# A change to a kernel

A Trainium2 kernel in raw Bass. Each change is traced through the code before it is run; then its result is given, and at the end why.

## The inputs

From the reference program:

~~~python
kernel_name = 'mk_conv_preact_d4_conv_nhwc64_r2_b68665'
~~~

The reference program's inputs, by name, type and shape:

~~~text
x: float32 [1, 256, 256, 32]
L0_conv_src_mask: int32 [1, 256]
L0_conv_norm_scale: float32 [32]
L0_conv_norm_bias: float32 [32]
L0_conv_Wl: float32 [32, 64]
L0_conv_bl: float32 [64]
L0_conv_Wr: float32 [32, 64]
L0_conv_br: float32 [64]
L0_conv_Wlg: float32 [32, 64]
L0_conv_blg: float32 [64]
L0_conv_Wrg: float32 [32, 64]
L0_conv_brg: float32 [64]
L0_conv_Wog: float32 [32, 64]
L0_conv_bog: float32 [64]
L0_conv_out_norm_scale: float32 [64]
L0_conv_out_norm_bias: float32 [64]
L0_conv_Wo: float32 [64, 32]
L0_conv_bo: float32 [32]
L1_conv_src_mask: int32 [1, 256]
L1_conv_norm_scale: float32 [32]
L1_conv_norm_bias: float32 [32]
L1_conv_Wl: float32 [32, 64]
L1_conv_bl: float32 [64]
L1_conv_Wr: float32 [32, 64]
L1_conv_br: float32 [64]
L1_conv_Wlg: float32 [32, 64]
L1_conv_blg: float32 [64]
L1_conv_Wrg: float32 [32, 64]
L1_conv_brg: float32 [64]
L1_conv_Wog: float32 [32, 64]
L1_conv_bog: float32 [64]
L1_conv_out_norm_scale: float32 [64]
L1_conv_out_norm_bias: float32 [64]
L1_conv_Wo: float32 [64, 32]
L1_conv_bo: float32 [32]
L2_conv_src_mask: int32 [1, 256]
L2_conv_norm_scale: float32 [32]
L2_conv_norm_bias: float32 [32]
L2_conv_Wl: float32 [32, 64]
L2_conv_bl: float32 [64]
L2_conv_Wr: float32 [32, 64]
L2_conv_br: float32 [64]
L2_conv_Wlg: float32 [32, 64]
L2_conv_blg: float32 [64]
L2_conv_Wrg: float32 [32, 64]
L2_conv_brg: float32 [64]
L2_conv_Wog: float32 [32, 64]
L2_conv_bog: float32 [64]
L2_conv_out_norm_scale: float32 [64]
L2_conv_out_norm_bias: float32 [64]
L2_conv_Wo: float32 [64, 32]
L2_conv_bo: float32 [32]
L3_conv_W_in: float32 [32, 128]
L3_conv_conv_w: float32 [64, 4]
L3_conv_conv_b: float32 [64]
L3_conv_W_x: float32 [64, 34]
L3_conv_W_dt: float32 [2, 64]
L3_conv_b_dt: float32 [64]
L3_conv_A_log: float32 [64, 16]
L3_conv_D_skip: float32 [64]
L3_conv_W_out: float32 [64, 32]
~~~

## The kernel

This version passes the check below. Parts that the changes do not touch are left out, as marked.

~~~python
from contextlib import ExitStack
import concourse.bass as bass
from concourse import mybir
P = 128
F32 = mybir.dt.float32
BF16 = mybir.dt.bfloat16
I32 = mybir.dt.int32
ALU = mybir.AluOpType
ACT = mybir.ActivationFunctionType
def mamba_layer(nc, shared, dt_dram, out):
    T, N = out.shape[2], out.shape[1]
    DM = 32
    D = 64
    TAPS = 4
# ... lines 15 to 19 left out
    W = 2 * HALF
    DG = 8
    S = 2 * DG
# ... lines 23 to 26 left out
        def sb(name, shape, dt=F32):
            return ctx.enter_context(nc.sbuf_tensor("m_" + name, shape, dt))
# ... lines 29 to 55 left out
        hs = sb("hs", [P, H_RING, W])
# ... lines 57 to 60 left out
        py = [ps(f"py{q}", [P, HALF]) for q in range(2)]
        zeroed, stat_done, avg_done, gn_log, gn_ready = (
            sem(n) for n in ("zeroed", "stat_done", "avg_done", "gn_log", "gn_ready"))
# ... lines 64 to 439 left out
ROWS = COLS = 256
C = 32
HID = 64
BAND = 4
TAPS_B = 2 * BAND + 1
UNIT = 512
HALFROWS = 32
UNITS = 16
LAYERS = 3
TRI_W = ("w_r", "w_rg", "w_l", "w_lg", "w_og")
DIAG = HALFROWS * TAPS_B
LROW = 15 * TAPS_B
HC = 4
WIN_B = P - 2 * BAND
# ... lines 454 to 459 stand in the diff
            return ctx.enter_context(nc.sbuf_tensor("t_" + name, shape, dt))
        def sem(name):
            return ctx.enter_context(nc.semaphore("t_" + name))
        xc = sb("xc", [P, 2 * HALFROWS * COLS + 2 * BAND])
        xn = shared.big
        rwin = shared.late[:, :].rearrange("p (s k) -> p s k", s=W_RING)
        vwin = sb("vwin", [P, W_RING, HC * COLS])
        lwin = sb("lwin", [P, W_RING, HC * LROW])
        tile = sb("tile", [P, T_RING, UNIT])
        gate = sb("gate", [P, G_RING, UNIT])
        sq = sb("sq", [P, SQ_RING, UNIT])
# ... lines 471 to 477 stand in the diff
        sel1, sel3 = sb("sel1", [P, 2, P]), sb("sel3", [P, 4, P])
        mats = {n: sb(n, [P, P]) for n in TRI_W}
# ... lines 480 to 505 stand in the diff
        BLOCKS1 = [list(range(8 * b, 8 * b + 8)) for b in range(4)]
        BLOCKS3 = [list(range(a, b)) for a, b in ((0, 8), (8, 14), (14, 22), (22, 28), (28, 32))]
# ... lines 508 to 510 left out
        TILES = 68
# ... lines 512 to 551 left out
        def bc1_bank(n):
# ... lines 553 to 560 stand in the diff
            tiles, gates, squares, blocks = 0, 0, 0, 0
            release = {}
            last_tile, last_gate = {}, {}
            stores, loads = [0] * T_RING, [0] * T_RING
            win_loads, win_stores = [0] * W_RING, [0] * W_RING
# ... lines 566 to 569 left out
            def take_tile(key):
                nonlocal tiles
                slot = tiles % T_RING
                tiles += 1
                at[key] = slot
                release[key] = last_tile.get(slot)
                last_tile[slot] = key
                return slot
# ... lines 578 to 588 left out
            for l in range(LAYERS):
                for b, what in ((0, "mean"), (1, "dev"), (3, "bias"), (2, "shift")):
                    fill(b, (l, what))
                for st in STEPS:
# ... lines 593 to 621 left out
                            take_gate((l, "sig", n, p))
# ... lines 623 to 629 stand in the diff
                        take_square((l, "sq1", n))
# ... lines 631 to 642 left out
                        use[l, "root3", b] = (blocks, at[l, "sq3", BLOCKS3[b][-1], 1] + 1)
# ... lines 644 to 658 stand in the diff
        use, at, release = numbering()
        last_chunk = TILES // 2 - 1
        full = [sem(f"full{i}") for i in range(8)]
        free = [sem(f"free{i}") for i in range(8)]
        tile_stored = [sem(f"tile_stored{i}") for i in range(T_RING)]
        tile_loaded = [sem(f"tile_loaded{i}") for i in range(T_RING)]
        win_loaded = [sem(f"win_loaded{i}") for i in range(W_RING)]
# ... lines 666 to 684 stand in the diff
                return
            l, kind, n, p = before
            if kind == "r":
# ... lines 688 to 690 left out
        with nc.Block() as block:
# ... lines 692 to 730 stand in the diff
                    for tt in (t - 1, t):
                        sp.wait_ge(free[band_bank(tt)], use[l, "band", tt])
                    if q < 32:
                        w_, hc = divmod(q, 16)
                        lo, hi = (0, P - BAND) if w_ == 0 else (BAND, P - BAND)
                        row = w_ * WIN_B
                        sp.dma_start(v_dram[row + lo:row + hi, HC * hc:HC * hc + HC, :].rearrange("j h k -> j (h k)"),
# ... lines 738 to 785 stand in the diff
                        sp.wait_ge(free[3], use[l - 1, "y2", 2 * UNITS - 1])
                    for dst, name in layer_loads:
                        sp.dma_start(dst[tuple(slice(None) for _ in dst.shape)], w[f"l{l}_{name}"]).then_inc(w_loaded, 16)
                    for s, st in enumerate(STEPS):
                        for n in STEPS[s + 1]["a3"] if s + 1 < len(STEPS) else ():
# ... lines 791 to 802 stand in the diff
                        if l == LAYERS - 1:
                            if s == 60:
                                t = TILES - 1
# ... lines 806 to 808 left out
                            for n in st["bc3"]:
                                store_x(n)
                                if n == 15:
                                    sp.wait_ge(x_stored[0], 16 * 4 * UNITS)
                                    hand_over(0, 64)
# ... lines 814 to 825 stand in the diff
                    if use[key] > 1:
                        pe.wait_ge(free[b], use[key] - 1)
                def prepare(l):
# ... lines 829 to 842 left out
                    nc.tensor.matmul(bank[2][:, 0:1], norm_w[:, :], gn_mean[:, :], start=True, stop=True).then_inc(full[2], 1)
                def left_side(l, part):
                    for w_ in range(2) if part == 0 else ():
# ... lines 846 to 855 stand in the diff
                        wait_bank(4 + w_, (l, "lvar", w_))
                        nc.tensor.matmul(bank[4 + w_][:, 0:DIAG], mean32[:, :], sd[:, w_, :], start=True, stop=True).then_inc(full[4 + w_], 1)
                    if part in (2, 3):
# ... lines 859 to 867 left out
                def turn_left(l, k):
                    if k == 0:
# ... lines 870 to 879 stand in the diff
                    pe.wait_ge(rstd_done, use[l, kind, b][0])
                    return rstd[:, use[l, kind, b][0] % 2, :], i
                def band(l, t):
                    q, j = divmod(t, 2)
# ... lines 884 to 902 stand in the diff
                        if g % 2 == 1:
                            m.then_inc(full[first + g // 2], 1)
# ... lines 905 to 911 stand in the diff
                def first_square(l, kind, b):
                    if use[l, kind, b][0] > 1:
                        pe.wait_ge(log_done, use[l, kind, b][0] - 1)
                pe.wait_ge(consts, 16 * len(const_loads))
                for l in range(LAYERS):
                    prepare(l)
                    pe.wait_ge(w_scaled, l + 1)
                    for st in STEPS:
# ... lines 920 to 933 left out
                        for n in st["v3"]:
# ... lines 935 to 937 left out
                            if n % 2 == 0:
                                pe.wait_ge(sq3_done, 4 * UNITS * l + 2 * n + 4)
                            for p in range(2):
                                cg = 64 * (i % 2) + 32 * p
# ... lines 942 to 955 stand in the diff
# ... lines 956 to 992 left out
            def _(a):
# ... lines 994 to 1001 left out
                def norm_root(l):
# ... lines 1003 to 1009 stand in the diff
                last_bc = {}
                for l in range(LAYERS):
                    for kind, bc, blocks, bc_bank in (("root1", "bc1", BLOCKS1, bc1_bank), ("root3", "bc3", BLOCKS3, bc3_bank)):
# ... lines 1013 to 1051 left out
                for l in range(LAYERS):
                    norm_root(l)
                    a.wait_ge(bias_done, l + 1)
                    for st in STEPS:
# ... lines 1056 to 1059 left out
                        for n in st["a1"]:
# ... lines 1061 to 1063 left out
                            nc.scalar.activation(xn_unit(n), bank[0][:, :], ACT.Identity, bias=norm_b[:, 0:1]).then_inc(free[0], 1)
                        for part in st["left"]:
                            left_side(l, part)
# ... lines 1067 to 1075 stand in the diff
                                q = at[l, "sq3", n, p]
# ... lines 1077 to 1079 left out
                            for p in range(2):
                                key = (l, "open", n, p)
# ... lines 1082 to 1084 left out
                        for n in st["gate1"]:
                            tables(SIGS)
                            for p in range(2):
# ... lines 1088 to 1090 left out
                                nc.scalar.activation(gate[:, at[key], :], bank[4 + p][:, :], ACT.Sigmoid, bias=bias[:, 3:4]).then_inc(free[4 + p], 1)
                        for n in st["y1"]:
                            a.wait_ge(full[2], use[l, "y1", n])
# ... lines 1094 to 1106 stand in the diff
                def prepare(l):
                    v.wait_ge(gn_mid, l + 1)
# ... lines 1109 to 1123 left out
                    nc.vector.tensor_scalar(norm_b[:, :], bank[2][:, 0:1], -1.0, None, ALU.mult).then_inc(free[2], 1)
                    v.wait_ge(free[2], use[l, "shift"])
# ... lines 1126 to 1132 stand in the diff
                    nc.vector.tensor_scalar(w_o[:, :], w_o[:, :], vec64[:, 5:6], None, ALU.mult).then_inc(w_scaled, 1)
                def left_side(l, part):
                    for w_ in range(2) if part == 1 else ():
                        v.wait_ge(lroot_done, 2 * l + w_ + 1)
                        nc.vector.tensor_tensor(xd[:, w_, :], xd[:, w_, :], sd[:, w_, :], ALU.mult).then_inc(lnorm_done, 1)
                    for p in range(2) if part in (2, 3) else ():
# ... lines 1139 to 1164 stand in the diff
                for l in range(LAYERS):
# ... lines 1166 to 1208 left out
            def _(g_):
# ... lines 1210 to 1212 left out
                            g_.wait_ge(tile_stored[slot], use[l, "stores", n][slot])
                def load_window(l, q):
# ... lines 1215 to 1222 left out
                    if q < 32:
                        w_, hc = divmod(q, 16)
                        row = w_ * WIN_B
                        g_.dma_start(rwin[:, slot, :], r_dram[row:row + P, HC * hc:HC * hc + HC, :].rearrange("j h k -> j (h k)")
# ... lines 1227 to 1240 stand in the diff
                    if q == 0:
                        g_.wait_ge(lc_loaded, 16 * LC_LOADS * (l + 1))
                        g_.wait_ge(consts, 16 * len(const_loads))
# ... lines 1244 to 1254 stand in the diff
                            q = at[l, "sq1", n]
                            g_.wait_ge(free[0], use[l, "c1", n])
# ... lines 1257 to 1259 left out
                        for n in st["bc3"]:
                            g_.wait_ge(free[bc3_bank(n)], use[l, "bc3", n])
                            nc.gpsimd.tensor_tensor(x_unit(n), x_unit(n), xn_unit(n), ALU.add).then_inc(x_done, 1)
# ... lines 1263 to 1270 stand in the diff
        return np.zeros(s, np.float32)
    def two_blocks(t):
        r, c = t.shape
# ... lines 1274 to 1285 stand in the diff
    var1, var3, sel1, sel3 = zeros(P, 2, 32), zeros(P, 4, 32), zeros(P, 2, P), zeros(P, 4, P)
    for g in range(4):
        p, half = divmod(g, 2)
        for v in range(2):
            var1[32 * g:32 * g + 32, v, 4 * v + g] = 1 / 32
            sel1[4 * v + g::32, v, 32 * g:32 * g + 32] = 1
# ... lines 1292 to 1298 stand in the diff
        o = f"l{layer}_"
        for dst, name in (("w_r", "Wr"), ("w_rg", "Wrg"), ("w_l", "Wl"), ("w_lg", "Wlg"), ("w_og", "Wog")):
# ... lines 1301 to 1303 left out
        a[o + "vec64"] = np.tile(np.stack([k(n) for n in (
            "bl", "br", "blg", "brg", "bog", "out_norm_scale", "out_norm_bias")], 1), (2, 1))
# ... lines 1306 to 1313 stand in the diff
    w_in, w_z, taps = zeros(P, P), zeros(P // 2, P), zeros(P, 2, P)
# ... lines 1315 to 1341 left out
class Shared:
    def __init__(self, nc, ctx):
        self.big = ctx.enter_context(nc.sbuf_tensor("big", [P, ROWS * COLS // 4], F32))
        self.late = ctx.enter_context(nc.sbuf_tensor("late", [P, 3 * HC * COLS], F32))
# ... lines 1346 to 1352 stand in the diff
                                   ("w_skip", P, (P,)), ("vecs", P, (2,)), ("a_log", P, (8,)), ("spread", P, (8, P)),
                                   ("gather", P, (8, HID))):
# ... lines 1355 to 1364 left out
def kernel(**inputs):
# ... lines 1366 to 1369 left out
    arrays = _layout({n: np.asarray(v) for n, v in inputs.items()})
# ... lines 1371 to 1377 stand in the diff
    out = nc.dram_tensor("out_cm", (C, COLS, ROWS), F32, kind="ExternalOutput").ap()
    dt_dram = nc.dram_tensor("dt_rows", (2, 2, 64, 2, 512), F32, kind="Internal").ap()
# ... lines 1380 to 1382 left out
~~~

## The check

Each version is built for the chip and then run in the instruction-level simulator with its race detector on. The run must end, and the outputs must be finite and agree with the reference within bounds. A version can fail by a data race, a semaphore race, a deadlock, NaN or inf, wrong values, a read of memory that it has not written, or a refusal by the build. The simulator fills memory that was never written with NaN and refuses most reads of bytes that still belong to an earlier tile. The race detector takes semaphore waits and drains, with what follows from them, as order. Queue order serves between TensorE's matmuls and transposes, except in the row-tile case below; on another engine it does not order a compute instruction's write after an earlier compute instruction's read, whatever the distance. It also counts as data races, when nothing orders them, two engines on one PSUM bank and 32-partition quadrant, reads included; two matmuls from different row tiles of one tiling mode into one bank and quadrant; and two Pool instructions in which different Q7 cores both read or both write the same 16 partitions, the cores being counted from each operand's start partition. A wait on an engine's compute instruction covers its earlier compute instructions. Most reads of SBUF or PSUM bytes last written under another tensor's name are refused, padding included.

## Change 1, to the kernel above

~~~diff
--- before.py
+++ after.py
@@ -454,6 +454,7 @@
 ROW_C = ROWS - 16
 def triangle_layers(nc, w, scratch, x3, shared):
     left_dram, corner_dram, r_dram, v_dram = scratch
+    LEFT = 2 * TAPS_B * HID
     T_RING, G_RING, SQ_RING, W_RING = 6, 4, 4, 3
     with ExitStack() as ctx:
         def sb(name, shape, dt=F32):
@@ -471,7 +472,8 @@
         rstd = sb("rstd", [P, 2, UNIT])
         lc = sb("lc", [P, 2, TAPS_B, HID])
         band_mask = sb("band_mask", [P, LROW])
-        ident = sb("ident", [P, P])
+        ident = sb("ident", [P, P + HID])
+        block_mask = sb("block_mask", [P, P])
         avg, center32, mean32, center64 = (sb(n, [P, P]) for n in ("avg", "center32", "mean32", "center64"))
         norm_w = sb("norm_w", [P, P])
         var1, var3 = sb("var1", [P, 2, 32]), sb("var3", [P, 4, 32])
@@ -480,26 +482,29 @@
         w_r, w_rg, w_l, w_lg, w_og = (mats[n] for n in TRI_W)
         w_o, w_ob = (sb(n, [P, 2 * C]) for n in ("w_o", "w_ob"))
         vec32, vec64, small = sb("vec32", [P, 3]), sb("vec64", [P, 7]), sb("small", [P, 14])
-        mask_rows, mask_k = sb("mask_rows", [P, 4, HALFROWS + 2 * BAND]), sb("mask_k", [P, COLS])
+        mask_k = sb("mask_k", [P, COLS])
         stats = shared.stats
         bias, mean_var, group_dev, eps = (small[:, a:b] for a, b in ((0, 5), (5, 7), (7, 9), (9, 11)))
         gn_scale, gn_mean, norm_b = (small[:, i:i + 1] for i in (11, 12, 13))
         bank = [ctx.enter_context(nc.psum_tensor(f"t_bank{i}", [P, UNIT], F32)) for i in range(8)]
         flat = rwin[:, :, :].rearrange("p s k -> p (s k)")
         xd, sd, sl = (flat[:, 2 * DIAG * i:2 * DIAG * (i + 1)].rearrange("p (w d) -> p w d", w=2) for i in range(3))
-        left = flat[:, 6 * DIAG:10 * DIAG].rearrange("p (q d) -> p q d", q=4)
-        mask_i = sq[:, 0, 0:4 * (HALFROWS + 2 * BAND)].bitcast(I32).rearrange("p (q r) -> p q r", q=4)
-        mask_ki = sq[:, 1, 0:COLS].bitcast(I32)
-        left_t = vwin[:, :, :].rearrange("p s k -> p (s k)")[:, 0:2 * TAPS_B * HID].rearrange(
-            "p (f d h) -> p f d h", f=2, d=TAPS_B)
-        zeros = xn[:, 0:1536]
+        left = flat[:, 6 * DIAG:10 * DIAG].rearrange("p (m d) -> p m d", d=TAPS_B)
+        mask_i = sq[:, 0:3, :].rearrange("p s k -> p (s k)")[:, 0:4 * DIAG].bitcast(I32).rearrange("p (m d) -> p m d", d=TAPS_B)
+        mask_ki = sq[:, 3, 0:COLS].bitcast(I32)
+        mask_rows = lwin[:, :, :].rearrange("p s k -> p (s k)")[:, 0:4 * DIAG].rearrange("p (m d) -> p m d", d=TAPS_B)
+        corner = norm_w[:, :].rearrange("p (i e) -> p i e", e=2 * HC)
+        left_t = vwin[:, :, :].rearrange("p s k -> p (s k)")[:, 0:2 * LEFT].rearrange(
+            "p (e d h) -> p e d h", e=2, d=2 * TAPS_B)
         def x_unit(n):
             o = BAND + n * UNIT
             return xc[:, o:o + UNIT]
         def xn_unit(n):
             return xn[:, n * UNIT:(n + 1) * UNIT]
-        def first_row(n, g):
-            return P * (n // UNITS) + HALFROWS * g + 2 * (n % UNITS)
+        def first_row(n, p):
+            return P * (n // UNITS) + HID * p + 4 * (n % UNITS)
+        def tile_rows(t, row):
+            return bass.AP(t.tensor, t.offset + row * HID * COLS, [[COLS, P], [2 * HID * COLS, 2], [1, COLS]])
         def pair(t, p):
             return t[2 * C * p:2 * C * p + 2 * C]
         A3 = list(range(2 * UNITS))
@@ -553,8 +558,6 @@
             return (7, 1 if n < 22 else 0)[n % 2]
         def bc3_bank(n):
             return (7, 3)[n % 2]
-        def chunk_dmas(q):
-            return 1 if q < 32 else 8
         def numbering():
             filled = [0] * 8
             use, at = {}, {}
@@ -623,7 +626,7 @@
                     for n in st["val1"]:
                         for p in range(2):
                             fill(2 + p, (l, "val", n, p))
-                            stores[take_tile((l, "r", n, p))] += 32
+                            stores[take_tile((l, "r", n, p))] += 16
                             use[l, "stored", n, p] = stores[at[l, "r", n, p]]
                         use[l, "stores", n] = tuple(stores)
                     for n in st["v1"]:
@@ -644,15 +647,15 @@
                 for n in A3:
                     for p in range(2):
                         key = (l, "v", n, p)
-                        loads[take_tile(key)] += 32
+                        loads[take_tile(key)] += 16
                         use[l, "loaded", n, p] = loads[at[key]]
                 for q in range(TILES // 2):
                     slot = chunks % W_RING
                     chunks += 1
                     at[l, "chunk", q] = slot
-                    win_loads[slot] += 16 * (1 if q < 32 else 12)
+                    win_loads[slot] += 16
                     use[l, "win", q] = win_loads[slot]
-                    win_stores[slot] += 16 * chunk_dmas(q)
+                    win_stores[slot] += 16
                     use[l, "out", q] = win_stores[slot]
                     use[l, "outs", q] = tuple(win_stores)
             return use, at, release
@@ -666,19 +669,19 @@
         win_stored = [sem(f"win_stored{i}") for i in range(W_RING)]
         x_loaded = [sem(f"x_loaded{i}") for i in range(4)]
         x_stored = [sem(f"x_stored{i}") for i in range(2)]
-        names = ("consts", "zeroed", "cleared", "w_loaded", "stat_done", "gn_rs", "gn_mid", "gn_out",
+        names = ("consts", "zeroed", "w_loaded", "stat_done", "gn_rs", "gn_mid", "gn_out",
                  "w_scaled", "mask_done", "bias_done", "sq1_done", "sq3_done", "var_done", "log_done", "rstd_done", "x_done",
-                 "lroot_done", "lnorm_done", "l_masked", "l_stored", "lc_loaded", "l_built")
-        (consts, zeroed, cleared, w_loaded, stat_done, gn_rs, gn_mid, gn_out,
+                 "lroot_done", "lnorm_done", "l_masked", "l_stored", "lc_loaded", "corner_loaded", "l_built")
+        (consts, zeroed, w_loaded, stat_done, gn_rs, gn_mid, gn_out,
          w_scaled, mask_done, bias_done, sq1_done, sq3_done, var_done, log_done, rstd_done, x_done,
-         lroot_done, lnorm_done, l_masked, l_stored, lc_loaded, l_built) = map(sem, names)
+         lroot_done, lnorm_done, l_masked, l_stored, lc_loaded, corner_loaded, l_built) = map(sem, names)
         const_loads = ((avg, "avg"), (center32, "center32"), (mean32, "mean32"), (center64, "center64"),
-                       (ident, "ident"), (band_mask, "band_mask"), (var1, "var1"), (var3, "var3"), (sel1, "sel1"), (sel3, "sel3"))
+                       (ident, "ident"), (block_mask, "block_mask"), (band_mask, "band_mask"), (var1, "var1"), (var3, "var3"), (sel1, "sel1"), (sel3, "sel3"))
         layer_loads = tuple((mats[n], n) for n in TRI_W) + (
             (w_o, "w_o"), (vec32, "vec32"), (vec64, "vec64"), (mask_i, "mask_rows"), (mask_ki, "mask_cols"))
         ALL_W = 16 * len(layer_loads)
-        L_STORES = 24
-        LC_LOADS = 18
+        L_STORES = LC_LOADS = 4
+        CORNER_LOADS = 8
         def tile_free(eng, key):
             before = release[key]
             if before is None:
@@ -692,39 +695,31 @@
             @block.sync
             def _(sp):
                 for part in range(4):
-                    w_, h = divmod(part, 2)
-                    for g in range(4):
-                        r0 = P * w_ + HALFROWS * g + 16 * h
-                        o = BAND + (w_ * HALFROWS + 16 * h) * COLS
-                        sp.dma_start(xc[C * g:C * g + C, o:o + 16 * COLS],
-                                     w["x_cm"][:, r0:r0 + 16, :].rearrange("c r k -> c (r k)")).then_inc(x_loaded[part], 16)
-                sp.wait_ge(zeroed, 1)
-                sp.dma_start(corner_dram.rearrange("p c h i -> p (c h i)"), zeros).then_inc(cleared, 16)
+                    o = 16 * COLS * part
+                    sp.dma_start(xc[:, BAND + o:BAND + o + 16 * COLS], w["x_cm"][:, o:o + 16 * COLS]).then_inc(x_loaded[part], 16)
                 def store_right(l, n):
                     for p in range(2):
                         sp.wait_ge(free[2 + p], use[l, "val", n, p])
                         slot = at[l, "r", n, p]
-                        for hs in range(2):
-                            row = first_row(n, 2 * p + (hs ^ n % 2))
-                            sp.dma_start(r_dram[row:row + 2, :, :].rearrange("r h k -> h r k"),
-                                         tile[HID * hs:HID * hs + HID, slot, :].rearrange("h (r k) -> h r k", r=2)
-                                         ).then_inc(tile_stored[slot], 16)
+                        sp.dma_start(tile_rows(r_dram, first_row(n, p)), tile[:, slot, :].rearrange("q (r k) -> q r k", r=2)
+                                     ).then_inc(tile_stored[slot], 16)
                 def out_stored(l, q):
                     for slot in range(W_RING):
                         sp.wait_ge(win_stored[slot], use[l, "outs", q][slot])
                 def load_out(l, n):
                     if n == 0:
                         out_stored(l, 15)
-                    if n == 14:
+                    if n == 15:
+                        out_stored(l, 31)
+                    if n == 29:
                         out_stored(l, last_chunk)
                     for p in range(2):
                         key = (l, "v", n, p)
                         slot = at[key]
                         tile_free(sp, key)
-                        for hs in range(2):
-                            row = first_row(n, 2 * p + (hs ^ p))
-                            sp.dma_start(tile[HID * hs:HID * hs + HID, slot, :].rearrange("h (r k) -> h r k", r=2),
-                                         v_dram[row:row + 2, :, :].rearrange("r h k -> h r k")).then_inc(tile_loaded[slot], 16)
+                        row = first_row(n, p)
+                        src = tile_rows(v_dram, row) if row < ROW_C + BAND else tile_rows(corner_dram, row - ROW_C)
+                        sp.dma_start(tile[:, slot, :].rearrange("q (r k) -> q r k", r=2), src).then_inc(tile_loaded[slot], 16)
                 def store_window(l, q):
                     slot = at[l, "chunk", q]
                     t = 2 * q + 1
@@ -738,48 +733,18 @@
                                      vwin[lo:hi, slot, :]).then_inc(win_stored[slot], 16)
                     else:
                         c0 = HC * (q - 32)
-                        for hg in range(8):
-                            sp.dma_start(v_dram[ROW_C + BAND:ROWS, 8 * hg + c0:8 * hg + c0 + HC, :].rearrange("j h k -> j (h k)"),
-                                         vwin[16 * hg + BAND:16 * hg + 16, slot, :]).then_inc(win_stored[slot], 16)
+                        sp.dma_start(bass.AP(corner_dram.tensor, corner_dram.offset + c0 * COLS,
+                                             [[8 * COLS, 8], [HID * COLS, 16], [1, HC * COLS]]), vwin[:, slot, :]).then_inc(win_stored[slot], 16)
                 def store_x(n):
                     sp.wait_ge(x_done, 2 * UNITS * (LAYERS - 1) + n + 1)
                     for g in range(4):
-                        row = first_row(n, g)
-                        sp.dma_start(x3[:, row:row + 2, :].rearrange("c r k -> c (r k)"),
-                                     x_unit(n)[C * g:C * g + C, :]).then_inc(x_stored[n // UNITS], 16)
+                        row = first_row(n, g // 2) + (g % 2 ^ n % 2)
+                        sp.dma_start(x3[:, row:row + 3:2, :],
+                                     x_unit(n)[C * g:C * g + C, :].rearrange("c (r k) -> c r k", r=2)).then_inc(x_stored[n // UNITS], 16)
                 def hand_over(lo, hi):
                     for g in range(COLS // HID):
                         sp.dma_start(shared.xm[C * g:C * g + C, lo:hi, :], x3[:, lo:hi, HID * g:HID * g + HID]
                                      ).then_inc(shared.x_in, 16)
-                def store_left(l, q):
-                    if q == 0:
-                        sp.wait_ge(free[1], use[l, "lt", 2])
-                    p, w_ = divmod(q, 2)
-                    for half in range(2):
-                        row = P * w_ + HID * p + HALFROWS * half
-                        for again in range(2):
-                            sp.dma_start(left_dram[row:row + HALFROWS, TAPS_B * again:TAPS_B * again + TAPS_B, :].rearrange(
-                                "j d h -> j (d h)"),
-                                left_t[HALFROWS * q:HALFROWS * q + HALFROWS, half, :, :].rearrange("p d h -> p (d h)")
-                            ).then_inc(l_stored, 16)
-                def store_corner(l, first):
-                    if l == 0:
-                        sp.wait_ge(cleared, 16)
-                    for hg in range(first, first + 4):
-                        o = 16 * hg * 1536 + hg * 24
-                        sp.dma_start(bass.AP(corner_dram.tensor, corner_dram.offset + o, [[192, 8], [1536 + 1, 16], [1, TAPS_B]]),
-                                     left[HID + 8 * hg:HID + 8 * hg + 8, 3, :].rearrange("p (r d) -> p r d", d=TAPS_B)[:, 16:32, :]
-                                     ).then_inc(l_stored, 16)
-                def load_left(l, first):
-                    if first == 0:
-                        sp.wait_ge(l_stored, 16 * L_STORES * (l + 1))
-                    for w_ in range(2):
-                        for t in range(first, first + 3):
-                            count = len(range(t, P, TAPS_B))
-                            o = ((w_ * WIN_B + t) * 2 * TAPS_B + (TAPS_B - t) % TAPS_B) * HID
-                            sp.dma_start(lc[t:P:TAPS_B, w_, :, :].rearrange("p d h -> p (d h)"),
-                                         bass.AP(left_dram.tensor, left_dram.offset + o,
-                                                 [[2 * TAPS_B * TAPS_B * HID, count], [1, TAPS_B * HID]])).then_inc(lc_loaded, 16)
                 for l in range(LAYERS):
                     if l > 0:
                         sp.wait_ge(full[3], use[l - 1, "y2", 2 * UNITS - 1])
@@ -791,12 +756,6 @@
                             load_out(l, n)
                         for n in st["val1"]:
                             store_right(l, n)
-                        if 17 <= s < 21:
-                            store_left(l, s - 17)
-                        if 21 <= s < 23:
-                            store_corner(l, 4 * (s - 21))
-                        if 23 <= s < 26:
-                            load_left(l, 3 * (s - 23))
                         for t in st["band"]:
                             if t % 2 == 1:
                                 store_window(l, t // 2)
@@ -814,12 +773,11 @@
                                     hand_over(64, P)
                                 if n == 27:
                                     sp.wait_ge(x_stored[1], 16 * 4 * 12)
-                                    for g in range(3):
-                                        hand_over(first_row(16, g), first_row(28, g))
+                                    for p in range(2):
+                                        hand_over(first_row(16, p), first_row(28, p))
                 sp.wait_ge(x_stored[1], 16 * 4 * UNITS)
-                for g in range(3):
-                    hand_over(first_row(28, g), first_row(16, g + 1))
-                hand_over(first_row(16, 3), ROWS)
+                for p in range(2):
+                    hand_over(first_row(28, p), first_row(28, p) + 16)
             @block.tensor
             def _(pe):
                 def wait_bank(b, key):
@@ -846,10 +804,12 @@
                         wait_bank(2 + w_, (l, "ldiag", w_))
                         for g in range(4):
                             base = xc[C * g:C * g + C, 0:1]
-                            o = w_ * HALFROWS * COLS + P * w_ + HALFROWS * g
-                            diag = bass.AP(base.tensor, base.offset + o, [list(base.ap[0]), [COLS + 1, HALFROWS], [1, TAPS_B]])
-                            m = nc.tensor.matmul(bank[2 + w_][C * g:C * g + C, 0:DIAG], norm_w[C * g:C * g + C, C * g:C * g + C],
-                                                 diag, start=True, stop=True, skip_group_check=True)
+                            out = bank[2 + w_][C * g:C * g + C, 0:DIAG].rearrange("p (a b r d) -> p a b r d", b=2, r=2, d=TAPS_B)
+                            for odd in range(2):
+                                o = w_ * HALFROWS * COLS + P * w_ + HID * (g // 2) + 2 * (COLS + 2) * odd + (g % 2 ^ odd)
+                                diag = bass.AP(base.tensor, base.offset + o, [list(base.ap[0]), [4 * (COLS + 2), 8], [COLS + 2, 2], [1, TAPS_B]])
+                                m = nc.tensor.matmul(out[:, :, odd, :, :], norm_w[C * g:C * g + C, C * g:C * g + C],
+                                                     diag, start=True, stop=True, skip_group_check=True)
                         m.then_inc(full[2 + w_], 1)
                     for w_ in range(2) if part == 1 else ():
                         pe.wait_ge(free[2 + w_], use[l, "ldiag", w_])
@@ -870,10 +830,11 @@
                         pe.wait_ge(l_masked, 3 * l + 3)
                     wait_bank(1, (l, "lt", k))
                     for d in range(4 * k, min(4 * k + 4, TAPS_B)):
-                        for q in range(4):
-                            m = nc.tensor.matmul(bank[1][HALFROWS * q:HALFROWS * q + HALFROWS, P * (d % 4):P * (d % 4) + P],
-                                                 left[:, q, :].rearrange("p (r d) -> p r d", d=TAPS_B)[:, :, d], ident[:, :],
-                                                 start=True, stop=True, skip_group_check=True)
+                        for w_ in range(2):
+                            for odd in range(2):
+                                o = HALFROWS * (2 * w_ + odd)
+                                m = nc.tensor.matmul(bank[1][o:o + HALFROWS, P * (d % 4):P * (d % 4) + P], left[:, o:o + HALFROWS, d],
+                                                     ident[:, HID * odd:HID * odd + P], start=True, stop=True, skip_group_check=True)
                     m.then_inc(full[1], 1)
                 def rstd_rows(l, kind, n):
                     b, i = (in_block1 if kind == "root1" else in_block3)[n]
@@ -884,19 +845,18 @@
                     b, slot = band_bank(t), at[l, "chunk", q]
                     if j == 0:
                         pe.wait_ge(win_loaded[slot], use[l, "win", q])
-                        if q < 32:
-                            pe.wait_ge(l_built, 32 * l + q + 1)
+                        pe.wait_ge(l_built, TILES // 2 * l + q + 1)
                     wait_bank(b, (l, "band", t))
                     for e in range(2):
                         h = 2 * j + e
                         m = nc.tensor.matmul(bank[b][:, e * COLS:(e + 1) * COLS], lwin[:, slot, LROW * h + BAND:LROW * h + BAND + P],
                                              rwin[:, slot, h * COLS:(h + 1) * COLS], start=(e == 0), stop=True, skip_group_check=True)
                     m.then_inc(full[b], 1)
-                def project(l, kind, n, mat, first):
+                def project(l, kind, n, mat, first, flip=0):
                     for p in range(2):
                         wait_bank(first + p, (l, kind, n, p))
                     for g in range(4):
-                        hs = g % 2 ^ n % 2
+                        hs = g % 2 ^ n % 2 ^ (flip & g // 2)
                         m = nc.tensor.matmul(bank[first + g // 2][HID * hs:HID * hs + HID, :],
                                              mat[C * g:C * g + C, HID * (g % 2):HID * (g % 2) + HID],
                                              xn_unit(n)[C * g:C * g + C, :], start=True, stop=True, skip_group_check=True)
@@ -905,7 +865,7 @@
                 def output(b, n, mat, halves):
                     for p in range(2):
                         for hs in range(2):
-                            g = 2 * p + (hs ^ n % 2)
+                            g = 2 * p + (hs ^ n % 2 ^ p)
                             m = nc.tensor.matmul(bank[b][C * g:C * g + C, :], mat[HID * hs:HID * hs + HID, C * hs:C * hs + C],
                                                  halves[p][HID * hs:HID * hs + HID, :], start=True, stop=True, skip_group_check=True)
                     return m
@@ -942,14 +902,14 @@
                                 nc.tensor.matmul(bank[6][cg:cg + 32, :], var3[:, i // 2, :], sq[:, at[l, "sq3", n, p] % SQ_RING, :],
                                                  start=(i < 2), stop=True, skip_group_check=True).then_inc(var_done, 1)
                         for n in st["a3"]:
-                            project(l, "og", n, w_og, 4)
+                            project(l, "og", n, w_og, 4, flip=1)
                             for p in range(2):
                                 wait_bank(p, (l, "c3", n, p))
                             for p in range(2):
                                 slot = at[l, "v", n, p]
                                 pe.wait_ge(tile_loaded[slot], use[l, "loaded", n, p])
                                 for hs in range(2):
-                                    o = HID * (hs ^ p ^ n % 2)
+                                    o = HID * (hs ^ p)
                                     m = nc.tensor.matmul(bank[p][o:o + HID, :], center64[HID * hs:HID * hs + HID, HID * hs:HID * hs + HID],
                                                          tile[HID * hs:HID * hs + HID, slot, :], start=True, stop=True, skip_group_check=True)
                                 m.then_inc(full[p], 1)
@@ -1003,7 +963,7 @@
                     tables(LOGS)
                     a.wait_ge(full[1], use[l, "dev"])
                     if l == 0:
-                        a.wait_ge(zeroed, 2)
+                        a.wait_ge(zeroed, 1)
                     nc.scalar.activation(gn_scale[:, :], bank[1][:, 0:1], ACT.Ln, bias=eps[:, 0:1]).then_inc(free[1], 1)
                     a.wait_ge(free[1], use[l, "dev"])
                     nc.scalar.activation(gn_scale[:, :], gn_scale[:, :], ACT.Exp, scale=-0.5).then_inc(gn_rs, 1)
@@ -1067,9 +1027,10 @@
                         for k in st["lt"]:
                             d0, d1 = 4 * k, min(4 * k + 4, TAPS_B)
                             a.wait_ge(full[1], use[l, "lt", k])
-                            nc.scalar.copy(left_t[:, :, d0:d1, :].rearrange("p f d h -> p d f h"),
-                                           bank[1][:, 0:P * (d1 - d0)].rearrange("p (d f h) -> p d f h", f=2, h=HID)
-                                           ).then_inc(free[1], 1)
+                            for again in (0, TAPS_B):
+                                m = nc.scalar.copy(left_t[:, :, again + d0:again + d1, :].rearrange("p e d h -> p d e h"),
+                                                   bank[1][:, 0:P * (d1 - d0)].rearrange("p (d e h) -> p d e h", e=2, h=HID))
+                            m.then_inc(free[1], 1)
                         for n in st["a3"]:
                             tables(SIGS)
                             for p in range(2):
@@ -1094,13 +1055,12 @@
                             nc.scalar.copy(xn_unit(n), bank[2][:, :]).then_inc(free[2], 1)
             @block.vector
             def _(v):
-                nc.vector.memset(zeros, 0.0).then_inc(zeroed, 1)
                 nc.vector.memset(xc[:, 0:BAND], 0.0)
                 nc.vector.memset(xc[:, BAND + 2 * HALFROWS * COLS:], 0.0)
                 nc.vector.memset(eps[:, 0:1], 1e-5)
                 nc.vector.memset(eps[:, 1:2], 1e-6).then_inc(zeroed, 1)
                 for part in range(4):
-                    v.wait_ge(x_loaded[part], 64)
+                    v.wait_ge(x_loaded[part], 16)
                     for n in range(8 * part, 8 * part + 8):
                         m = nc.vector.bn_stats(stats[:, n, :], x_unit(n))
                 m.then_inc(gn_mid, 1)
@@ -1126,7 +1086,7 @@
                     v.wait_ge(free[3], use[l, "bias"])
                     for t in (w_r, w_rg, w_l, w_lg, w_og):
                         nc.vector.tensor_scalar(t[:, :], t[:, :], vec32[:, 0:1], None, ALU.mult)
-                    nc.vector.tensor_copy(mask_rows[:, :, :], mask_i)
+                    nc.vector.tensor_copy(mask_rows, mask_i)
                     nc.vector.tensor_copy(mask_k[:, :], mask_ki).then_inc(bias_done, 1)
                     nc.vector.tensor_scalar(w_ob[:, :], w_o[:, :], vec64[:, 6:7], None, ALU.mult).then_inc(mask_done, 1)
                     v.wait_ge(mask_done, l + 1)
@@ -1139,26 +1099,29 @@
                         w_ = part - 2
                         v.wait_ge(free[4 + p], use[l, "lgate", w_, p])
                         v.wait_ge(full[2 + p], use[l, "lval", w_, p])
-                        nc.vector.scalar_tensor_tensor(left[:, 2 * p + w_, :], bank[2 + p][:, 0:DIAG], bias[:, 0:1], sl[:, p, :],
-                                                       ALU.add, ALU.mult).then_inc(free[2 + p], 1)
+                        for odd in range(2):
+                            o = P // 2 * w_ + HALFROWS * odd + HALFROWS // 2 * p
+                            pick = lambda t: t.rearrange("p (a b r) -> p a b r", b=2, r=2 * TAPS_B)[:, :, odd, :]
+                            m = nc.vector.scalar_tensor_tensor(
+                                left[:, o:o + HALFROWS // 2, :].rearrange("p (a r) d -> p a (r d)", r=2), pick(bank[2 + p][:, 0:DIAG]),
+                                bias[:, 0:1], pick(sl[:, p, :]), ALU.add, ALU.mult)
+                        m.then_inc(free[2 + p], 1)
                     if part < 4:
                         return
                     for p in range(2):
                         v.wait_ge(free[2 + p], use[l, "lval", 1, p])
-                    l4 = left[:, :, :].rearrange("p q (r d) -> p q r d", d=TAPS_B)
+                    l4 = left[:, :, :]
                     for again in range(2):
-                        nc.vector.tensor_tensor(l4, l4, mask_rows[:, :, BAND:BAND + HALFROWS].unsqueeze(3).to_broadcast(
-                            [P, 4, HALFROWS, TAPS_B]), ALU.mult).then_inc(l_masked, 1)
+                        nc.vector.tensor_tensor(l4, l4, mask_rows[:, :, BAND:BAND + 1].to_broadcast(
+                            [P, P, TAPS_B]), ALU.mult).then_inc(l_masked, 1)
                         v.wait_ge(l_masked, 3 * l + 1 + again)
-                    base = mask_rows[:, 0:1, 0:1]
-                    mi = bass.AP(base.tensor, base.offset, [list(base.ap[0]), [HALFROWS + 2 * BAND, 4], [1, HALFROWS], [1, TAPS_B]])
-                    nc.vector.tensor_tensor(l4, l4, mi, ALU.mult).then_inc(l_masked, 1)
+                    nc.vector.tensor_tensor(l4, l4, mask_rows, ALU.mult).then_inc(l_masked, 1)
                 def band(l, t):
                     q, j = divmod(t, 2)
                     b, slot = band_bank(t), at[l, "chunk", q]
                     v.wait_ge(full[b], use[l, "band", t])
-                    if j == 0 and use[l, "out", q] > 16 * chunk_dmas(q):
-                        v.wait_ge(win_stored[slot], use[l, "out", q] - 16 * chunk_dmas(q))
+                    if j == 0 and use[l, "out", q] > 16:
+                        v.wait_ge(win_stored[slot], use[l, "out", q] - 16)
                     nc.vector.tensor_tensor(vwin[:, slot, UNIT * j:UNIT * j + UNIT].rearrange("p (h k) -> p h k", k=COLS),
                                             bank[b][:, :].rearrange("p (h k) -> p h k", k=COLS),
                                             mask_k[:, :].unsqueeze(1).to_broadcast([P, 2, COLS]), ALU.mult).then_inc(free[b], 1)
@@ -1227,14 +1190,32 @@
                                      ).then_inc(win_loaded[slot], 16)
                     else:
                         c0 = HC * (q - 32)
-                        for c in range(HC):
-                            o = LROW * c + BAND
-                            g_.dma_start(lwin[:, slot, o:o + P].rearrange("p (h i) -> p h i", h=8),
-                                         corner_dram[:, c0 + c, :, BAND:BAND + 16]).then_inc(win_loaded[slot], 16)
-                        for hg in range(8):
-                            g_.dma_start(rwin[16 * hg:16 * hg + 16, slot, :],
-                                         r_dram[ROW_C:ROWS, 8 * hg + c0:8 * hg + c0 + HC, :].rearrange("j h k -> j (h k)")
-                                         ).then_inc(win_loaded[slot], 16)
+                        g_.dma_start(rwin[:, slot, :], bass.AP(r_dram.tensor, r_dram.offset + (ROW_C * HID + c0) * COLS,
+                                                               [[8 * COLS, 8], [HID * COLS, 16], [1, HC * COLS]])).then_inc(win_loaded[slot], 16)
+                def store_left(l):
+                    g_.wait_ge(free[1], use[l, "lt", 2])
+                    for w_ in range(2):
+                        for odd in range(2):
+                            o = HALFROWS * (2 * w_ + odd)
+                            g_.dma_start(bass.AP(left_dram.tensor, left_dram.offset + (P * w_ + 4 * odd) * LEFT,
+                                                 [[8 * LEFT, 16], [2 * LEFT, 2], [1, 2 * LEFT]]),
+                                         left_t[o:o + HALFROWS, :, :, :].rearrange("p e d h -> p (e d h)")).then_inc(l_stored, 16)
+                def load_left(l):
+                    g_.wait_ge(l_stored, 16 * L_STORES * (l + 1))
+                    for w_ in range(2):
+                        for lo, hi in ((0, 126), (126, P)):
+                            o = (w_ * WIN_B + lo) * LEFT + TAPS_B * HID
+                            taps = [[LEFT - HID, min(TAPS_B, hi - lo)], [1, TAPS_B * HID]]
+                            g_.dma_start(lc[lo:hi, w_, :, :].rearrange("p d h -> p (d h)"),
+                                         bass.AP(left_dram.tensor, left_dram.offset + o,
+                                                 ([[TAPS_B * LEFT, 14]] if lo == 0 else []) + taps)).then_inc(lc_loaded, 16)
+                def load_corner(l):
+                    g_.wait_ge(full[0], use[l, "c1", 2 * UNITS - 1])
+                    for hg in range(8):
+                        o = ROW_C * LEFT + BAND * HID + 8 * hg
+                        g_.dma_start(corner[16 * hg:16 * hg + 16, :, :],
+                                     bass.AP(left_dram.tensor, left_dram.offset + o, [[LEFT - HID, 16], [HID, 16], [1, 2 * HC]])
+                                     ).then_inc(corner_loaded, 16)
                 def build_left(l, q):
                     slot = at[l, "chunk", q]
                     w_, hc = divmod(q, 16)
@@ -1244,11 +1225,20 @@
                     if q >= W_RING:
                         t = 2 * (q - W_RING) + 1
                         g_.wait_ge(full[band_bank(t)], use[l, "band", t])
-                    nc.gpsimd.tensor_tensor(lwin[:, slot, :].rearrange("p (h m c) -> p h m c", h=HC, c=TAPS_B),
-                                            band_mask[:, :].rearrange("p (m c) -> p m c", c=TAPS_B).unsqueeze(1).to_broadcast(
-                                                [P, HC, 15, TAPS_B]),
-                                            lc[:, w_, :, HC * hc:HC * hc + HC].rearrange("p c h -> p h c").unsqueeze(2).to_broadcast(
-                                                [P, HC, 15, TAPS_B]), ALU.mult).then_inc(l_built, 1)
+                    if q == 32:
+                        g_.wait_ge(corner_loaded, 16 * CORNER_LOADS * (l + 1))
+                    if q < 32:
+                        nc.gpsimd.tensor_tensor(lwin[:, slot, :].rearrange("p (h m c) -> p h m c", h=HC, c=TAPS_B),
+                                                band_mask[:, :].rearrange("p (m c) -> p m c", c=TAPS_B).unsqueeze(1).to_broadcast(
+                                                    [P, HC, 15, TAPS_B]),
+                                                lc[:, w_, :, HC * hc:HC * hc + HC].rearrange("p c h -> p h c").unsqueeze(2).to_broadcast(
+                                                    [P, HC, 15, TAPS_B]), ALU.mult).then_inc(l_built, 1)
+                    else:
+                        nc.gpsimd.tensor_tensor(lwin[:, slot, :].rearrange("p (e m) -> p e m", e=HC)[:, :, BAND:BAND + P].rearrange(
+                                                    "p e (h i) -> p e h i", h=8),
+                                                block_mask[:, :].rearrange("p (h i) -> p h i", h=8).unsqueeze(1).to_broadcast([P, HC, 8, 16]),
+                                                corner[:, :, HC * (q - 32):HC * (q - 32) + HC].rearrange("p i e -> p e i").unsqueeze(2).to_broadcast(
+                                                    [P, HC, 8, 16]), ALU.mult).then_inc(l_built, 1)
                 for l in range(LAYERS):
                     for s, st in enumerate(STEPS):
                         for n in st["a1"]:
@@ -1263,8 +1253,13 @@
                         for t in STEPS[s + 2]["band"] if s + 2 < len(STEPS) else ():
                             if t % 2 == 0:
                                 load_window(l, t // 2)
-                                if t < 64:
-                                    build_left(l, t // 2)
+                                build_left(l, t // 2)
+                        if s == 16:
+                            store_left(l)
+                        if s == 19:
+                            load_left(l)
+                        if s == 41:
+                            load_corner(l)
 def _layout(f):
     import numpy as np
     def zeros(*s):
@@ -1274,12 +1269,17 @@
         b = zeros(2 * r, 2 * c)
         b[:r, :c] = b[r:, c:] = t
         return b
-    a = {"x_cm": f["x"][0].transpose(2, 0, 1)}
+    def rows_of(p, half):
+        return np.array([[P * w_ + HID * p + 2 * r + (half ^ r // 2 % 2) for r in range(HALFROWS)] for w_ in range(2)])
+    a = {"x_cm": np.concatenate([f["x"][0][rows_of(p, half).reshape(-1)].transpose(2, 0, 1).reshape(C, -1)
+                                 for p in range(2) for half in range(2)])}
     a["avg"] = np.kron(np.ones((4, 4), np.float32) / 4, np.eye(C, dtype=np.float32))
     a["mean32"] = np.kron(np.eye(4, dtype=np.float32), np.full((32, 32), 1 / 32, np.float32))
     a["center32"] = np.eye(P, dtype=np.float32) - a["mean32"]
     a["center64"] = np.eye(P, dtype=np.float32) - np.kron(np.eye(2, dtype=np.float32), np.full((64, 64), 1 / 64, np.float32))
-    a["ident"] = np.eye(P, dtype=np.float32)
+    a["ident"] = np.tile(np.eye(P, dtype=np.float32), (1, 2))[:, :P + HID]
+    near = np.abs(np.arange(16)[:, None] - np.arange(16)[None]) <= BAND
+    a["block_mask"] = np.kron(np.eye(8), near).astype(np.float32)
     a["band_mask"] = zeros(P, LROW)
     for j in range(P):
         a["band_mask"][j, j:j + TAPS_B] = 1
@@ -1292,7 +1292,7 @@
         for v in range(4):
             var3[64 * half:64 * half + 64, v, 4 * v + half] = 1 / 64
             for odd in range(2):
-                sel3[64 * odd + 32 * p + 4 * v + (half ^ odd), v, 32 * g:32 * g + 32] = 1
+                sel3[64 * odd + 32 * p + 4 * v + (half ^ odd ^ p), v, 32 * g:32 * g + 32] = 1
     a["var1"], a["var3"], a["sel1"], a["sel3"] = var1, var3, sel1, sel3
     for layer in range(3):
         k = lambda n: f[f"L{layer}_conv_{n}"]
@@ -1306,8 +1306,9 @@
         m = k("src_mask")[0]
         padded = np.zeros(ROWS + 2 * BAND, m.dtype)
         padded[BAND:BAND + ROWS] = m
-        rows = np.stack([np.stack([padded[128 * w_ + 64 * p + 32 * half:][:HALFROWS + 2 * BAND]
-                                   for p in range(2) for w_ in range(2)]) for half in range(2)])
+        rows = np.stack([np.concatenate([rows_of(p, half)[w_].reshape(8, 2, 2)[:, odd].reshape(-1)
+                                         for w_ in range(2) for odd in range(2) for p in range(2)]) for half in range(2)])
+        rows = padded[rows[:, :, None] + np.arange(TAPS_B)]
         a[o + "mask_rows"] = np.repeat(rows, 64, axis=0)
         a[o + "mask_cols"] = np.repeat(m[None], P, axis=0)
     W_in, conv_w, W_x = f["L3_conv_W_in"], f["L3_conv_conv_w"], f["L3_conv_W_x"]
@@ -1346,7 +1347,7 @@
         self.stats = ctx.enter_context(nc.sbuf_tensor("stats", [P, 2 * UNITS, 6], F32))
         self.xm = self.big[:, :].rearrange("p (t n) -> p t n", t=ROWS)
         self.x_in, self.w_in = (ctx.enter_context(nc.semaphore(n)) for n in ("x_in", "w_in"))
-        self.X_LOADS = 16 * 4 * (2 + 3 + 4)
+        self.X_LOADS = 16 * 4 * (2 + 2 + 2)
         self.weights, at = [], 0
         for name, parts, shape in (("avg", P, (P,)), ("w_in", P, (P,)), ("conv_w", P, (2, P)), ("w_z", P // 2, (P,)),
                                    ("wx_dt", 4, (P,)), ("w_dt", 4, (P,)), ("w_bc", P, (2, P)), ("w_out", P, (2 * C,)),
@@ -1371,7 +1372,7 @@
     w = {n: nc.dram_tensor("in_" + n, t.shape, mybir.dt.from_np(t.dtype), kind="ExternalInput").ap()
          for n, t in arrays.items()}
     left_dram = nc.dram_tensor("left_factor", (ROWS, 2 * TAPS_B, HID), F32, kind="Internal").ap()
-    corner_dram = nc.dram_tensor("corner_factor", (P, 8, 8, 24), F32, kind="Internal").ap()
+    corner_dram = nc.dram_tensor("corner_out", (16, HID, COLS), F32, kind="Internal").ap()
     r_dram = nc.dram_tensor("right_factor", (ROWS, HID, COLS), F32, kind="Internal").ap()
     v_dram = nc.dram_tensor("band_out", (ROWS, HID, COLS), F32, kind="Internal").ap()
     x3 = nc.dram_tensor("x_layer3", (C, ROWS, COLS), F32, kind="Internal").ap()
~~~

### Trace

1. Hunks, in diff order.
 - `LEFT` = 2·9·64 = 1152.
 - `ident` grows to 192 columns and `block_mask` is new.
 - The own `mask_rows` tile goes. It becomes a view of `lwin`, `corner` a view of `norm_w`, `left_t` 2304 columns of `vwin`, and `mask_i`/`mask_ki` four slots of `sq`. `zeros` goes.
 - `first_row(n, p)` steps by 4 rows and `tile_rows` is new.
 - Counts become 16 per tile load or store and per window. `cleared` goes and `corner_loaded` comes.
 - SP: one x load per part, merged tile and window DMAs, `corner_dram` as an output buffer, new `hand_over` ranges; its left-factor moves go.
 - PE: diagonal APs, transposes, `flip`, `output`, `center64`.
 - ACT: `zeroed` 1 and doubled taps.
 - DVE: split `scalar_tensor_tensor`, and masks.
 - Pool: `store_left`, `load_left`, `load_corner`, and `build_left` for q ≥ 32.
 - Host layouts, `X_LOADS` 16·4·6, `corner_out`.

2. Does the new row layout agree with itself? Group g = 2p+half, unit n, line c holds row 128w+64p+4(n%16)+2c+(half^n%2). In `rows_of`, r = 2(n%16)+c gives the same number. `store_x` writes `row:row + 3:2`, two rows two apart. `tile_rows` takes partition 64·hs+h to row first_row+hs, and `project` without flip puts half^n%2 in hs. These meet.

3. Flip: `og` lands at hs = half^n%2^p. The v tile has hs = half^n%2 and `o = HID * (hs ^ p)` moves it to the same place. `output` inverts it with `hs ^ n % 2 ^ p`. `sel3` has `half ^ odd ^ p`, where odd is i%2, equal to n%2 because every block in `BLOCKS3` starts even. Values agree.

4. Diagonal: the address needed is (32w+r)·256+row+d, which is 8192w+128w+64p+258r+(half^odd)+d. With r = 4a+2·odd+c the AP steps 4·258 and 258 and the offset 516·odd fit. The last element is 63·256+255+8 = 16391, inside the width 16392. Both `odd` matmuls use start, on disjoint columns; on trn2 `first_mm` clears bits, not data, as the Trainium skill's PSUM page states, so the first result stays.

5. Left factor: `left` index 64w+32·odd+16p+2a+c matches the host mask order over w, odd, p. In the transpose, column 64e+h picks q = (64e+h+64·odd)%128, so e = half^odd, which is the row's low bit. `store_left` sends partition 2(8p+a)+c to row 128w+4·odd+64p+8a+2c, then 2·1152 elements for e = 0, 1. Rows 0 to 255 are each written once, with taps doubled to 18.

6. `load_left`: partition j starts at tap 9−j%9, 9 taps, at most 18. 14·9 = 126 partitions plus 2 make 128, in 4 DMAs, equal to `LC_LOADS`. The corner takes tap 4+i−j of row 240+j. |i−j| ≤ 4 gives taps 0 to 8; other elements fall in written rows, are finite, and are zeroed by `block_mask`. Orientation equals that of `lc`: column i+4 = j+d.

7. Aliases. `mask_rows` uses 1152 of 1620 columns of `lwin`. Its last read increments `l_masked`, PE waits 3l+3, and the store, `lc_loaded` and the first build follow. `left_t` reaches 2304 of 3072 columns of `vwin`; the first band write waits on `full[b]`, behind `l_built`, `lc_loaded` and `l_stored`, so the stores have landed. `corner` overwrites `norm_w` after `full[0]` of c1 unit 31, and earlier PE instructions are covered. `mask_i` spans 1152 of the 1536 columns of slots 0 to 2 and `mask_ki` is in slot 3; `w_scaled`, which PE awaits before its steps, follows the copies.

8. Output windows: n = 14, p = 1 needs rows 120–123, and window 0 writes 0–123. n = 15 needs 124–127, which window 1 writes (124–243), hence `out_stored(l, 31)`. Row 244 is n = 29, p = 1, the first from `corner_dram`, after `last_chunk`. These waits are no earlier in demand than the former one at n = 14.

9. DMA shapes such as [16, 2, 2304] against [32, 2304] have equal element counts. Nothing printed says how the builder compares them, so no verdict rests on that. Pool and DVE operands have at most three free dims.

10. `hand_over`: the count is 2 at n = 15, 2 at n = 27 and 2 at the end, matching `X_LOADS`. Rows at n = 27: p = 0 128–175, p = 1 192–239, all stored by units 16 to 27, so the DRAM source is ready. What of the destination? `shared.xm` is `big` viewed with t = 256 and 64 columns per t, and `xn = shared.big`. Rows 192–239 are columns 12288 to 15359. `xn_unit(28)` is columns 14336–14847 and unit 29 is 14848–15359. Both lie inside, on all partitions.

11. Are units 28 and 29 finished then? SP has waited `x_done` for n+1 = 28 in-layer units and `x_stored[1]` ≥ 768, both covering units up to 27. Pool's later `nc.gpsimd.tensor_tensor(x_unit(n), x_unit(n), xn_unit(n), ALU.add)` for n = 28 and 29 reads exactly those bytes, and its printed wait is `free[bc3_bank(n)]`, not `x_in`. No order runs from the DMA write to that read, or back. The old code handed over only g = 0..2, whose last row 215 ends at column 13823, the end of unit 26; the held-back group g = 3 was the one that hit units 28 up. The new p = 1 range lost that guard.

12. Other `hand_over` ranges: p = 0 covers columns 8192–11263, units 16 to 21, done. The final pair follows `x_stored[1]` at 1024, hence all units. Rows 0–127 cover units 0 to 15 after `x_stored[0]`.

13. Ranking: the sole fault found is the early hand-over in the last layer, writing SBUF that Pool still has to read for units 28 and 29. No wait orders them on any schedule, so the race detector should report it before output values are compared. Forecast: a data race.

Verdict before the run: it fails with a data race (chance of passing: 5 in 100).

### Result

The version failed with a data race.

~~~text
RaceCondition: Single-core race (core 0)
WRITE(big) without proper synchronization with prior op READ(big) which is Pool instruction #446, but this WRITE is only synchronized with Pool instructions through #445. The current op is SDMA packets on HWDGE queue of SP (qSPDynamicHW) engines 0,1,2,3,4,5,6,7,8,9,10,11,12,13,14,15 (#657 on engine 0).
Prior Instruction I-13760 :  PL TensorTensor wait:S[t_free7]>=170 out=[dt.float32@t_xc_set+14340:[[16392, 128], [1, 512]]] in=[dt.float32@t_xc_set+14340:[[16392, 128], [1, 512]], dt.float32@big_set+14336:[[16384, 128], [1, 512]]] op=AluOpType.add  update:S[t_x_done]++1
Current Instruction I-1359 :  SP DMACopy out=[dt.float32@big_set+12288:[[16384, 32], [64, 48], [1, 64]]] in=[dt.float32@x_layer3_set+49152:[[65536, 32], [256, 48], [1, 64]]] queue=qSPDynamicHW mode=Copy oob_is_err=True cce_op=AluOpType.bypass single_packet=False ant_dge_precooked=True  update:S[x_in]+=16
~~~

## Trying a fix

Step 11 found this fault. The write at `big` 12288, 48 rows of 64, is its p = 1 hand-over; Pool #446 reads from 14336, unit 28. The early range must end at row 14336/64 = 224, and the final one must start there.

~~~diff
--- before.py
+++ after.py
@@ -775,8 +775,8 @@
                                     sp.wait_ge(x_stored[1], 16 * 4 * 12)
                                     for p in range(2):
-                                        hand_over(first_row(16, p), first_row(28, p))
+                                        hand_over(first_row(16, p), min(first_row(28, p), 28 * UNIT // HID))
                 sp.wait_ge(x_stored[1], 16 * 4 * UNITS)
                 for p in range(2):
-                    hand_over(first_row(28, p), first_row(28, p) + 16)
+                    hand_over(min(first_row(28, p), 28 * UNIT // HID), first_row(28, p) + 16)
             @block.tensor
             def _(pe):
~~~

The early p = 1 range becomes rows 192 to 223, columns 12288 to 14335, which are units 24 to 27, already waited for. Rows 224 to 255 follow the wait for all stores. Rows 128 to 175 and 176 to 191 stay as they were, and each pair still makes two calls, so `X_LOADS` holds. The remaining risk is a later fault, such as wrong values, that the race hid. Chance of passing: 88 in 100.

The patched version passed the check.

The pass confirms that ending the early p = 1 range at row 224 and moving rows 224 to 239 to the final hand-over cures the fault; the patched version was not run on a chip. Those 16 rows give up their early hand-over. The p = 0 ranges and the call count are unchanged. Row 224 is the latest end that the waits already passed allow, not the only one: holding the whole p = 1 range back until the final wait would order it too.

## Why change 1 failed

The rule is the check's own: a write needs a semaphore order after an earlier read of the same bytes by another engine. A stored DRAM source does not give the destination that order. Before the change, holding back all of g = 3 kept the early ranges clear of the units that Pool had still to read.

A chip could be harmed too (not run): nothing stops the DMA landing before the add reads `xn`. The Trainium skill's architecture page calls unsynced concurrent access to the same memory a real hazard.

The trace in hindsight. The forecast was right. Step 11 decided it, on the ranges that step 10 formed. The message names the unit-28 add; unit 29 lies in the same range but is not in the message. The old limit, column 13823 at the end of unit 26, recounts correctly, as do the six calls behind `X_LOADS`. Step 9 left the builder's treatment of DMA shapes open; the first run settles that for this build, since the program was built and ran as far as the race. The trace named no second fault, and the patched version passed without showing one.

To carry over. When a change regroups rows handed into a buffer that aliases live data, convert each destination range to columns and compare it with the last unit whose reads the issuing queue has waited for. Checking that the source rows are stored is not enough.
